# A change to a kernel

A Trainium2 kernel in Tile. Each change is traced through the code before it is run; then its result is given, and at the end why.

## The reference

~~~python
import numpy as np
import jax
import jax.numpy as jnp
def _softmax(x, axis=-1):
    return jax.nn.softmax(x, axis=axis)
def _gelu(x):
    return jax.nn.gelu(x, approximate=True)
def _silu(x):
    return jax.nn.silu(x)
def _sigmoid(x):
    return jax.nn.sigmoid(x)
def _layernorm(x, axis=-1, eps=1e-5):
    m = jnp.mean(x, axis=axis, keepdims=True)
    v = jnp.var(x, axis=axis, keepdims=True)
    return (x - m) / jnp.sqrt(v + eps)
def _scatter_add(tgt, idx, src, axis=0):
    return tgt.at[idx].add(src)
def _segment_sum(src, seg, n):
    return jax.ops.segment_sum(src, seg, n)
kernel_name = 'mk_conv_preact_d2_conv_nchw256_f8a961'
def setup_inputs(seed: int = 0):
    np.random.seed(seed)
    _w = jnp.asarray
    def _rec_inputs():
        import jax
        import jax.numpy as jnp
        _gk = jax.random.key(seed)
        x = -0.0002928 + 1 * jax.random.normal(jax.random.fold_in(_gk, 1), (4, 256, 64, 64), jnp.float32)
        return x
    x = _rec_inputs()
    def _L0_conv_setup():
        import jax, jax.numpy as jnp
        import numpy as np
        from jax import lax
        NUM_HEADS = 8
        HEAD_DIM = 32
        DIM = NUM_HEADS * HEAD_DIM
        SR = 2
        B, H, W = (4, 64, 64)
        key = jax.random.key(seed)
        ks = jax.random.split(key, 6)
        x = jax.random.normal(ks[0], (B, DIM, H, W), dtype=jnp.float32)
        Wq = jax.random.normal(ks[1], (DIM, DIM), dtype=jnp.float32) * (1.0 / np.sqrt(DIM))
        Wk = jax.random.normal(ks[2], (DIM, DIM, SR, SR), dtype=jnp.float32) * (1.0 / np.sqrt(DIM * SR * SR))
        Wv = jax.random.normal(ks[3], (DIM, DIM, SR, SR), dtype=jnp.float32) * (1.0 / np.sqrt(DIM * SR * SR))
        rel_h = jax.random.normal(ks[4], (1, NUM_HEADS, HEAD_DIM, 1, H // SR), dtype=jnp.float32)
        rel_w = jax.random.normal(ks[5], (1, NUM_HEADS, HEAD_DIM, W // SR, 1), dtype=jnp.float32)
        return {'x': x, 'Wq': Wq, 'Wk': Wk, 'Wv': Wv, 'rel_h': rel_h, 'rel_w': rel_w}
    _L0_conv_all = _L0_conv_setup()
    _L0_conv_in = {k: v for k, v in _L0_conv_all.items() if k in ('Wq', 'Wk', 'Wv', 'rel_h', 'rel_w', )}
    del _L0_conv_all
    def _L1_conv_setup():
        import jax, jax.numpy as jnp
        import numpy as np
        from jax import lax
        DIM = 256
        NUM_HEADS = 8
        AREA = 4
        HEAD_DIM = DIM // NUM_HEADS
        def _conv1x1(x, w, b):
            return jnp.einsum('bchw,oc->bohw', x, w) + b[None, :, None, None]
        def _dwconv7(x, w, b):
            y = lax.conv_general_dilated(x, w, window_strides=(1, 1), padding=[(3, 3), (3, 3)], dimension_numbers=('NCHW', 'OIHW', 'NCHW'), feature_group_count=x.shape[1])
            return y + b[None, :, None, None]
        key = jax.random.key(seed)
        ks = jax.random.split(key, 7)
        B, C, H, W = (4, DIM, 64, 64)
        x = jax.random.normal(ks[0], (B, C, H, W), dtype=jnp.float32)
        s = 0.02
        w_qkv = jax.random.normal(ks[1], (3 * C, C), dtype=jnp.float32) * s
        b_qkv = jnp.zeros((3 * C,), dtype=jnp.float32)
        w_pe = jax.random.normal(ks[2], (C, 1, 7, 7), dtype=jnp.float32) * s
        b_pe = jnp.zeros((C,), dtype=jnp.float32)
        w_proj = jax.random.normal(ks[3], (C, C), dtype=jnp.float32) * s
        b_proj = jnp.zeros((C,), dtype=jnp.float32)
        return {'x': x, 'w_qkv': w_qkv, 'b_qkv': b_qkv, 'w_pe': w_pe, 'b_pe': b_pe, 'w_proj': w_proj, 'b_proj': b_proj}
    _L1_conv_all = _L1_conv_setup()
    _L1_conv_in = {k: v for k, v in _L1_conv_all.items() if k in ('w_qkv', 'b_qkv', 'w_pe', 'b_pe', 'w_proj', 'b_proj', )}
    del _L1_conv_all
    return {
        "x": x,
        "L0_conv_Wq": _L0_conv_in["Wq"],
        "L0_conv_Wk": _L0_conv_in["Wk"],
        "L0_conv_Wv": _L0_conv_in["Wv"],
        "L0_conv_rel_h": _L0_conv_in["rel_h"],
        "L0_conv_rel_w": _L0_conv_in["rel_w"],
        "L1_conv_w_qkv": _L1_conv_in["w_qkv"],
        "L1_conv_b_qkv": _L1_conv_in["b_qkv"],
        "L1_conv_w_pe": _L1_conv_in["w_pe"],
        "L1_conv_b_pe": _L1_conv_in["b_pe"],
        "L1_conv_w_proj": _L1_conv_in["w_proj"],
        "L1_conv_b_proj": _L1_conv_in["b_proj"],
    }
def reference(x, L0_conv_Wq, L0_conv_Wk, L0_conv_Wv, L0_conv_rel_h, L0_conv_rel_w, L1_conv_w_qkv, L1_conv_b_qkv, L1_conv_w_pe, L1_conv_b_pe, L1_conv_w_proj, L1_conv_b_proj):
    import jax
    import jax.numpy as jnp
    def _L0_conv_ref(x, Wq, Wk, Wv, rel_h, rel_w):
        import jax, jax.numpy as jnp
        import numpy as np
        from jax import lax
        NUM_HEADS = 8
        HEAD_DIM = 32
        DIM = NUM_HEADS * HEAD_DIM
        SR = 2
        B, H, W = (4, 64, 64)
        b, c, h, w = x.shape
        nh, hd = (NUM_HEADS, HEAD_DIM)
        scale = hd ** (-0.5)
        dn = ('NCHW', 'OIHW', 'NCHW')
        q = jnp.einsum('oc,bchw->bohw', Wq, x).reshape(b, nh, hd, h * w)
        k = lax.conv_general_dilated(x, Wk, window_strides=(SR, SR), padding='VALID', dimension_numbers=dn).reshape(b, nh, hd, -1)
        v = lax.conv_general_dilated(x, Wv, window_strides=(SR, SR), padding='VALID', dimension_numbers=dn).reshape(b, nh, hd, -1)
        attn = jnp.einsum('bhdn,bhdm->bhnm', q, k)
        pos = (rel_h + rel_w).reshape(nh, hd, -1)
        attn = attn + jnp.einsum('bhdn,hdm->bhnm', q, pos)
        attn = jax.nn.softmax(attn * scale, axis=-1)
        out = jnp.einsum('bhdm,bhnm->bhdn', v, attn).reshape(b, c, h, w)
        return out
    def _L1_conv_ref(x, w_qkv, b_qkv, w_pe, b_pe, w_proj, b_proj):
        import jax, jax.numpy as jnp
        import numpy as np
        from jax import lax
        DIM = 256
        NUM_HEADS = 8
        AREA = 4
        HEAD_DIM = DIM // NUM_HEADS
        def _conv1x1(x, w, b):
            return jnp.einsum('bchw,oc->bohw', x, w) + b[None, :, None, None]
        def _dwconv7(x, w, b):
            y = lax.conv_general_dilated(x, w, window_strides=(1, 1), padding=[(3, 3), (3, 3)], dimension_numbers=('NCHW', 'OIHW', 'NCHW'), feature_group_count=x.shape[1])
            return y + b[None, :, None, None]
        B, C, H, W = x.shape
        N = H * W
        nh, hd, area = (NUM_HEADS, HEAD_DIM, AREA)
        Na = N // area
        Ba = B * area
        qkv = _conv1x1(x, w_qkv, b_qkv)
        qkv = qkv.reshape(B, 3 * C, N).transpose(0, 2, 1)
        qkv = qkv.reshape(Ba, Na, nh, 3, hd)
        q = qkv[:, :, :, 0, :]
        k = qkv[:, :, :, 1, :]
        v = qkv[:, :, :, 2, :]
        scale = jnp.asarray(hd, x.dtype) ** (-0.5)
        attn = jnp.einsum('bihd,bjhd->bhij', q, k) * scale
        attn = jax.nn.softmax(attn, axis=-1)
        out = jnp.einsum('bhij,bjhd->bihd', attn, v)
        out = out.reshape(B, N, C)
        v_full = v.reshape(B, N, C)
        out = out.reshape(B, H, W, C).transpose(0, 3, 1, 2)
        v_full = v_full.reshape(B, H, W, C).transpose(0, 3, 1, 2)
        out = out + _dwconv7(v_full, w_pe, b_pe)
        return _conv1x1(out, w_proj, b_proj)
    def _gn(v, G=32, eps=1e-5):
        B_, C_, H_, W_ = v.shape
        g = v.reshape(B_, G, C_ // G, H_, W_)
        m = jnp.mean(g, axis=(2, 3, 4), keepdims=True)
        s = jnp.var(g, axis=(2, 3, 4), keepdims=True)
        return ((g - m) / jnp.sqrt(s + eps)).reshape(v.shape)
    def _ln_c(v, eps=1e-6):
        m = jnp.mean(v, axis=1, keepdims=True)
        s = jnp.var(v, axis=1, keepdims=True)
        return (v - m) / jnp.sqrt(s + eps)
    def _ln_t(v, eps=1e-5):
        m = jnp.mean(v, axis=-1, keepdims=True)
        s = jnp.var(v, axis=-1, keepdims=True)
        return (v - m) / jnp.sqrt(s + eps)
    def _to_tokens(v):
        B_, C_, H_, W_ = v.shape
        return v.reshape(B_, C_, H_ * W_).transpose(0, 2, 1)
    def _from_tokens(t, like):
        B_, C_, H_, W_ = like.shape
        return t.transpose(0, 2, 1).reshape(B_, C_, H_, W_)
    x = x + _L0_conv_ref(_gn(x), L0_conv_Wq, L0_conv_Wk, L0_conv_Wv, L0_conv_rel_h, L0_conv_rel_w)
    x = x + _L1_conv_ref(_gn(x), L1_conv_w_qkv, L1_conv_b_qkv, L1_conv_w_pe, L1_conv_b_pe, L1_conv_w_proj, L1_conv_b_proj)
    return x
~~~

## The kernel

This version passes the check below. Parts that the changes do not touch are left out, as marked.

~~~python
from collections import deque
from contextlib import ExitStack
import concourse.bass as bass
import concourse.tile as tile
from concourse import mybir
from concourse.masks import make_identity
from concourse._compat import with_exitstack
FP = mybir.dt.float32
I32 = mybir.dt.int32
AF = mybir.ActivationFunctionType
ALU = mybir.AluOpType
AX = mybir.AxisListType
P = 128
B, C, HH, WW = 4, 256, 64, 64
N = HH * WW
CT = C // P
NH, HD = 8, 32
NAREA = 4
TA = N // NAREA
RA = HH // NAREA
MK = 1024
NKT = MK // P
CH = 512
NCH = N // CH
RC = CH // WW
HALO = 3
# ... lines 27 to 29 left out
XP = WW + 8
BAND = HH // 2 + 2 * HALO
BROWS = 42
# ... lines 33 to 58 left out
):
    nc = tc.nc
    V, S, G, T = nc.vector, nc.scalar, nc.gpsimd, nc.tensor
    const = ctx.enter_context(tc.tile_pool(name="const", bufs=1))
    pool = ctx.enter_context(tc.tile_pool(name="work", bufs=1))
    psum = ctx.enter_context(tc.tile_pool(name="psum", bufs=1, space=bass.MemoryType.PSUM))
    dram = ctx.enter_context(tc.tile_pool(name="dram", bufs=1, space=bass.MemoryType.DRAM))
    xv = x.rearrange("b (t p) n -> b p t n", p=P)
    ov = out.rearrange("b (t p) n -> b p t n", p=P)
    xmid = [[dram.tile([P, CT, CH], FP, name=f"xmid_{b}_{c}") for c in range(NCH)] for b in range(B)]
    attd = [[dram.tile([P, CT, CH], FP, name=f"attd_{b}_{c}") for c in range(NCH)] for b in range(B - 1)]
    vals = dram.tile([HH + 2 * HALO + BROWS - BAND, C, B, XP], FP, name="vals")
    conv = dram.tile([C, B, N], FP, name="conv")
    bands = dram.tile([C // TC, 9, BROWS + HH // 2 - 1, TC], FP, name="bands")
    def chunk_tile(name):
        return pool.tile([P, CT, CH], FP, tag="chunk", name=name, bufs=6)
# ... lines 75 to 81 left out
    wq0_sb = const.tile([P, CT, C], FP, name="wq0_sb")
    wk0_sb = const.tile([P, CT, 4, C], FP, name="wk0_sb")
    wv0_sb = const.tile([P, CT, 4, C], FP, name="wv0_sb")
    wqkv_sb = const.tile([P, CT, 3, C], FP, name="wqkv_sb")
    wp_sb = const.tile([P, CT, C], FP, name="wp_sb")
# ... lines 87 to 89 left out
    relh_sb = const.tile([P, CT, 32], FP, name="relh_sb")
    relw_sb = const.tile([P, CT, 32], FP, name="relw_sb")
    nc.sync.dma_start(relh_sb, relh.rearrange("(t p) j -> p t j", p=P))
    nc.sync.dma_start(relw_sb, relw.rearrange("(t p) j -> p t j", p=P))
    nc.sync.dma_start(wqkv_sb, wqkv.rearrange("(t p) k o -> p t k o", p=P))
    nc.sync.dma_start(wp_sb, wproj.rearrange("(t p) o -> p t o", p=P))
    bqkv_sb = const.tile([P, 3, CT], FP, name="bqkv_sb")
    nc.sync.dma_start(bqkv_sb, bqkv.rearrange("k (t p) -> p k t", p=P))
    bpe_sb = const.tile([P, CT], FP, name="bpe_sb")
    nc.sync.dma_start(bpe_sb, bpe.rearrange("(t p) -> p t", p=P))
    bproj_sb = const.tile([P, CT], FP, name="bproj_sb")
    nc.sync.dma_start(bproj_sb, bproj.rearrange("(t p) -> p t", p=P))
    bpv_sb = const.tile([P, CT], FP, name="bpv_sb")
    V.tensor_add(bpv_sb, bpe_sb, bqkv_sb[:, 2, :])
# ... lines 104 to 120 left out
    vouts = [const.tile([P, CT, RC, XP], FP, name=f"vout_{n}") for n in range(2)]
    for vout in vouts:
        G.memset(vout, 0.0)
    sums = const.tile([P, 2, len(BLOCKS) * UNITS], FP, name="sums")
    def product(out, lhsT, rhs, start, stop):
        for i in range(4):
            cols = slice(HD * i, HD * i + HD)
# ... lines 128 to 142 stand in the diff
            advance()
        return made[key]
    stats, norms = {}, {}
    def stats_of(key):
        if key not in stats:
            stats[key] = pool.tile([P, CT, NCH, 6], FP, tag="st", name=f"st_{key[0]}{key[1]}", bufs=2)
        return stats[key]
    def plan_norm(key, g, j):
        name = f"{key[0]}{key[1]}"
        made = {}
        def aggregate():
            for tag, cols in (("mv", 2), ("gmean", 1), ("dev", 1), ("gvar", 1)):
                shape = [P, CT, cols] if cols > 1 else [P, CT]
                made[tag] = pool.tile(shape, FP, tag=tag, name=f"{tag}_{name}", bufs=2)
            mv = made["mv"]
            for t in range(CT):
                V.bn_aggr(out=mv[:, t, :], in_=stats[key][:, t].rearrange("p c s -> p (c s)"))
        def means():
            mv, mean, dev = made["mv"], made["gmean"], made["dev"]
            ps = ps_pair(f"gm_{name}")[:, 0, :CT]
            T.matmul(ps, lhsT=gmat, rhs=mv[:, :, 0], start=True, stop=True)
            S.copy(mean, ps)
# ... lines 165 to 167 left out
        def variances():
            ps = ps_pair(f"gv_{name}")[:, 0, :CT]
            T.matmul(ps, lhsT=gmat, rhs=made["dev"], start=True, stop=True)
            S.activation(made["gvar"], ps, AF.Identity, bias=eps)
            norm = pool.tile([P, 2, CT], FP, tag="norm", name=f"norm_{name}", bufs=8)
            shift, rstd = norm[:, 0, :], norm[:, 1, :]
            G.tensor_tensor(rstd, made["gvar"], neghalf, ALU.pow)
            G.tensor_tensor(shift, made["gmean"], rstd, ALU.mult)
            G.tensor_scalar(shift, shift, -1.0, None, ALU.mult)
            norms[key] = shift, rstd
        at(g, j, aggregate)
        at(g, j + 1, means)
        at(g, j + 3, variances)
    def normalize(key, dst, src, t):
        shift, rstd = norms[key]
        S.activation(dst, src, AF.Identity, bias=shift[:, t : t + 1], scale=rstd[:, t : t + 1])
    qs, ks, vs, atts, dens, avs = {}, {}, {}, {}, {}, {}
    def k_tile(key):
        return pool.tile([P, 2, MK], FP, tag="k", name="k_" + "_".join(map(str, key)), bufs=2)
    def v_tile(key):
        return pool.tile([P, NKT, C], FP, tag="v", name="v_" + "_".join(map(str, key)), bufs=2)
    def scores(unit, j):
        q, k = unit[1](), unit[2]()
        p = [pool.tile([P, 2, CH], FP, tag="p", name="p", bufs=10) for _ in range(2)]
        pairs = [ps_pair("s"), ps_pair("s")]
        for h in range(4):
            rows = slice(HD * h, HD * h + HD)
            T.matmul(
                pairs[h // 2][:, h % 2, :], lhsT=k[rows, unit[0], j * P : (j + 1) * P], rhs=q[rows, :],
                start=True, stop=True,
            )
        for i in range(2):
            S.activation(p[i], pairs[i], AF.Exp, scale=SCALE)
        return p
    def weighted(unit, j, p, av):
        v = unit[3]()
        for h in range(4):
            T.matmul(
                av[HD * h : HD * h + HD, :], lhsT=v[:, j, unit[0] * P + HD * h : unit[0] * P + HD * h + HD],
# ... lines 207 to 213 stand in the diff
            )
    def divide(g, unit):
        den_sb = pool.tile([P, CH], FP, tag="den", name="den_sb", bufs=1)
        few = pool.tile([P, 2, CH // HD], FP, tag="few", name="few", bufs=2)
        rows = dram.tile([4, CH], FP, tag="rows", name=f"rows_{g}", bufs=4)
        S.copy(den_sb, dens.pop(g))
        if g == len(units) - 1:
            rb = pool.tile([P, CH], FP, tag="p", name="rb", bufs=10)
            V.reciprocal(rb, den_sb)
            V.tensor_mul(unit[4]()[:, unit[0], :], avs.pop(g), rb)
            V.tensor_reduce(sums[:, 0, g : g + 1], den_sb, AX.X, ALU.add)
            V.tensor_reduce(sums[:, 1, g : g + 1], rb, AX.X, ALU.add)
            return
        nc.sync.dma_start(rows, den_sb[0:P:HD, :])
        nc.sync.dma_start(few[:, 0, :], rows.rearrange("h (q n) -> (h q) n", n=CH // HD))
        made = {}
        def reciprocals():
            rb = made["rb"] = pool.tile([P, CH], FP, tag="rb", name="rb", bufs=1)
            recs = dram.tile([4, CH], FP, tag="recs", name=f"recs_{g}", bufs=4)
            V.reciprocal(few[:, 1, :], few[:, 0, :])
            V.tensor_reduce(sums[:, :, g], few, AX.X, ALU.add)
            nc.sync.dma_start(recs.rearrange("h (q n) -> (h q) n", n=CH // HD), few[:, 1, :])
            for h in range(4):
                nc.sync.dma_start(rb[HD * h : HD * h + HD, :], recs[h : h + 1, :].to_broadcast([HD, CH]))
        def multiply():
            V.tensor_mul(unit[4]()[:, unit[0], :], avs.pop(g), made["rb"])
        at(g + 1, 5, reciprocals)
        at(g + 2, 1, multiply)
    def att_of(key):
        if key not in atts:
            atts[key] = pool.tile([P, CT, CH], FP, tag="att", name="att_" + "_".join(map(str, key)), bufs=1)
        return atts[key]
    def plan_a(b, u, prep):
        key = ("A", b)
# ... lines 248 to 251 left out
        def add_stats(c):
            for t in range(CT):
                V.bn_stats(out=stats_of(key)[:, t, c, :], in_=seen[c][:, t, :])
        taps = {}
        def load(a):
            areas[a] = [first[2 * a + half] if b == 0 else load_chunk(b, 2 * a + half, "xa") for half in range(2)]
        def make_taps(a):
            h = pool.tile([P, CT, TA], FP, tag="h", name=f"taps_{b}_{a}", bufs=3)
            taps[a] = h.rearrange("p t (u w n) -> p t u w n", u=2, w=2)
            for half, part in enumerate(areas.pop(a)):
                pixels = part.rearrange("p t (i u j w) -> p t u w i j", u=2, w=2, j=32)
                for t in range(CT):
                    for i in range(2):
                        normalize(
                            key,
# ... lines 267 to 338 stand in the diff
            V.tensor_add(xcs[c], xcs[c], atts["A", b, c])
        def store_chunk(c):
            xc = xcs.pop(c)
            for t in range(CT):
                V.bn_stats(out=stats_of(("B", b))[:, t, c, :], in_=xc[:, t, :])
            nc.sync.dma_start(xmid[b][c], xc)
        for c in range(NCH):
# ... lines 346 to 352 stand in the diff
        return [
            (
                n % 2,
                lambda n=n: need(qs, ("A", b, n // 2))[:, n % 2, :],
                lambda: need(ks, key),
                lambda: need(vs, key),
                lambda n=n: att_of(("A", b, n // 2)),
# ... lines 360 to 362 left out
    def plan_b(b, u):
        key = ("B", b)
        hs = {}
        def load(a):
            hs[a] = pool.tile([P, CT, TA], FP, tag="h", name=f"h1_{b}_{a}", bufs=3)
            for half in range(2):
                nc.sync.dma_start(hs[a][:, :, half * CH : (half + 1) * CH], xmid[b][2 * a + half])
        def norm(a):
# ... lines 371 to 435 stand in the diff
            cv = chunk_tile(f"cv_{b}_{c}")
            nc.sync.dma_start(cv, conv[:, b, c * CH : (c + 1) * CH].rearrange("(t p) n -> p t n", p=P))
            att = None
            if b < B - 1:
                att = chunk_tile(f"at_{b}_{c}")
                nc.sync.dma_start(att, attd[b][c])
            rest[c] = cv, att
        def add_conv(c):
            cv, att = rest[c]
            if att is None:
# ... lines 446 to 470 stand in the diff
                at(g, j + 1, lambda c=c: store_att(c))
# ... lines 472 to 483 stand in the diff
                lambda n=n: need(qs, ("B", b, n // 2))[:, n % 2, :],
                lambda n=n: need(ks, ("B", b, n // 4)),
                lambda n=n: need(vs, ("B", b, n // 4)),
                lambda n=n: att_of(("B", b, n // 2)),
            )
            for n in range(UNITS)
        ]
    def plan_zeros(g):
        def zeros():
            zero = pool.tile([P, 8 * B * XP], FP, tag="rows", name="zero", bufs=2)
            V.memset(zero, 0.0)
            for lo, hi in ((0, 3), (67, 71), (71, 74)):
                nc.sync.dma_start(
                    vals[lo:hi].rearrange("r c b x -> (r c b x)").rearrange("(p n) -> p n", n=8 * B * XP),
                    zero[: (hi - lo) * C // 8],
# ... lines 499 to 501 left out
        def taps():
            tap = pool.tile([NTAP, C], FP, tag="cout", name="tap", bufs=2)
            nc.sync.dma_start(tap, wpe.rearrange("c k -> k c"))
            for n in range(7):
                nc.sync.dma_start(
                    bands[:, :7, BAND - 1 - n, :].rearrange("k x c -> x k c"),
                    tap[7 * n : 7 * n + 7, :].rearrange("x (k c) -> x k c", c=TC),
# ... lines 509 to 514 stand in the diff
            made["h"] = chunk_tile(f"hv_{b}_{c}")
            nc.sync.dma_start(made["h"], xmid[b][c])
# ... lines 517 to 551 stand in the diff
                    nc.sync.dma_start(
                        xs[s * BROWS : (s + 1) * BROWS, half].rearrange("p c b x -> p (c b x)")[:, : size - s],
                        bass.AP(
                            tensor=vals.tensor, offset=vals.offset + (1 - half) * (HH // 2) * row + n * size + s,
                            ap=[[row, BROWS], [1, size - s]],
                        ),
                    )
            k, part = divmod(4 * n, TC)
            if part == 0:
                band = band_tiles[k] = pool.tile([3 * BROWS, 3, HH // 2, TC], FP, tag="band", name=f"band_{k}", bufs=2)
                step = (BROWS + HH // 2 - 1) * TC
                for s in range(3):
                    nc.sync.dma_start(
                        band[s * BROWS : (s + 1) * BROWS].rearrange("p g y c -> p g (y c)"),
                        bass.AP(
                            tensor=bands.tensor, offset=bands.offset + (9 * k + s) * step,
                            ap=[[TC, BROWS], [3 * step, 3], [1, HH // 2 * TC]],
                        ),
# ... lines 570 to 576 stand in the diff
                        c = 2 * (m // 2) + i
                        T.matmul(
# ... lines 579 to 586 stand in the diff
                nc.sync.dma_start(
                    conv[4 * n + 2 * ch : 4 * n + 2 * ch + 2].rearrange("i b (y x) -> y (i b) x", x=WW),
                    out[HH * ch : HH * (ch + 1)],
# ... lines 590 to 596 stand in the diff
    ends = {}
    for i, (layer, b) in enumerate(BLOCKS):
        u = i * UNITS
        if layer == "A":
            units += plan_a(b, u, u - UNITS)
            ends[b] = u + UNITS
            plan_norm(("B", b), u + UNITS + 1, 7)
# ... lines 604 to 606 left out
    for b in range(B):
        for c in range(NCH):
            plan_values(b, c, ends[b] + 2.0 + (0.4 if b == B - 1 else 1.5) * c)
    for n in range(C // 4):
        plan_conv(n, begin + pace * n)
    later, now = {}, [0]
    def soon(steps, f):
# ... lines 614 to 622 stand in the diff
            advance()
    engines = mybir.EngineType
    ctx.enter_context(
        tc.manual_schedule(engines={engines.PE, engines.Activation, engines.DVE, engines.Pool, engines.SP})
    )
    def sum_up(g, j, ps):
        for i in range(2):
            if j:
                soon(1, lambda i=i: V.tensor_add(ps[0][i], ps[0][i], ps[j][i]))
        if j == NKT - 1:
            soon(2, lambda: divisors(g, ps[0]))
            soon(2, lambda: divide(g, units[g]))
    before = None
    last = len(units) * NKT
    while now[0] < last or plan or later or side:
        g, j = divmod(now[0], NKT)
        if now[0] < last:
            if j == 0:
# ... lines 641 to 655 stand in the diff
                av = psum.tile([P, CH], FP, tag="av", name="av", bufs=1)
            sum_up(g, j, ps)
            before = units[g], j, ps[j], av
        for f in later.pop(now[0], []):
            f()
# ... lines 661 to 665 left out
    ps = ps_pair("count")[0:1, 0, 0:1]
    T.matmul(ps, lhsT=least, rhs=ones[:, 0:1], start=True, stop=True)
    V.tensor_scalar(bad, ps, -1.0, float(P), ALU.mult, ALU.add)
class PairUnit:
    def __init__(self, group, qd, s):
        self.group, self.qd, self.s = group, qd, s
# ... lines 672 to 688 left out
):
    nc = tc.nc
    V, S, G, T = nc.vector, nc.scalar, nc.gpsimd, nc.tensor
    const = ctx.enter_context(tc.tile_pool(name="gconst", bufs=1))
    pool = ctx.enter_context(tc.tile_pool(name="gwork", bufs=1))
    psum = ctx.enter_context(tc.tile_pool(name="gpsum", bufs=1, space=bass.MemoryType.PSUM))
    xv = x.rearrange("b (t p) n -> b p t n", p=P)
    ov = out.rearrange("b (t p) n -> b p t n", p=P)
# ... lines 697 to 703 left out
    wq0_sb = const.tile([P, CT, C], FP, name="wq0_sb")
    wk0_sb = const.tile([P, CT, 4, C], FP, name="wk0_sb")
    wv0_sb = const.tile([P, CT, 4, C], FP, name="wv0_sb")
    wqkv_sb = const.tile([P, CT, 3, C], FP, name="wqkv_sb")
    wp_sb = const.tile([P, CT, C], FP, name="wp_sb")
# ... lines 709 to 711 left out
    relh_sb = const.tile([P, CT, 32], FP, name="relh_sb")
    relw_sb = const.tile([P, CT, 32], FP, name="relw_sb")
# ... lines 714 to 719 left out
    bqkv_sb = const.tile([P, 3, CT], FP, name="bqkv_sb")
# ... lines 721 to 723 left out
    bproj_sb = const.tile([P, CT], FP, name="bproj_sb")
# ... lines 725 to 744 left out
    def ps_small(name):
        return psum.tile([P, CH], FP, tag="m", name=name, bufs=1)
    def ps_wide(name):
        return psum.tile([P, 2, CH], FP, tag="s", name=name, bufs=3)
# ... lines 749 to 795 left out
        for kt in tiles:
# ... lines 797 to 801 left out
        for kt in range(NKT):
# ... lines 803 to 806 left out
    def spread_heads(tiles, cols, ps, bias):
        for i in range(4):
            dst = tiles[i % 2][64 * (i // 2) : 64 * (i // 2) + 32, cols]
            rows = slice(32 * i, 32 * i + 32)
# ... lines 811 to 816 left out
    def project_heads(tiles, cols, w, h, hcols, bias, name, wide=False):
        ps = ps_any(name, wide)
# ... lines 819 to 822 left out
        qt, half = n // 2, n % 2
# ... lines 824 to 836 left out
        V.tensor_reduce(u.nm, u.mx, AX.X, ALU.max, negate=True)
    def max_rows(u):
        ps = ps_small("nm_rows")
# ... lines 840 to 847 left out
    def probs(u, kt):
        s = ps_wide("s_exp")
        for i in range(2):
            rows = slice(64 * i, 64 * i + 33)
# ... lines 852 to 856 left out
        S.activation(p, s, AF.Exp, scale=SCALE)
# ... lines 858 to 911 left out
    def layer0(b, xs):
# ... lines 913 to 917 left out
        ks = [k_tiles(f"k0_{qd}") for qd in range(2)]
        v = v_tile(f"v0")
        for a in range(NAREA):
            h = pool.tile([P, CT, RP * WW], FP, tag="h", name=f"h_0kv_{a}", bufs=2)
            taps = h[:, :, :TA].rearrange("p t (u w n) -> p t u w n", u=2, w=2)
# ... lines 923 to 929 left out
            for qd in range(2):
# ... lines 931 to 940 left out
                for i in range(4):
                    rows = slice(32 * i, 32 * i + 32)
# ... lines 943 to 957 left out
        hs, qs, atts = {}, {}, {}
        def make_h(a):
            hs[a] = normed(xs, mean, rstd, a * RA, (a + 1) * RA, f"0_{a}")
        def make_q(g, wide=False):
            c, qd = g // 2, g % 2
            qs[g] = pair_tiles("q", CH, 4, f"q0_{g}")
            project_heads(
                qs[g], slice(0, CH), wq0_sb[:, :, qd * P : (qd + 1) * P], hs[c // 2],
                slice((c % 2) * CH, (c % 2 + 1) * CH), None, f"q0ps_{g}", wide,
            )
# ... lines 968 to 975 left out
        def finish(c):
            add_stats(st1, xs[c // 2], c // 2, c % 2)
# ... lines 978 to 981 left out
        side = {u: [] for u in range(2 * ngroups)}
# ... lines 983 to 995 left out
    def layer1(b, xs, st):
        mean, rstd = group_stats(st, f"1")
        hs, qs, ks, vs, atts, pads, accs = {}, {}, {}, {}, {}, {}, {}
# ... lines 999 to 1005 left out
        def make_q(g, wide=False):
            a, half, qd = g // 4, g // 2 % 2, g % 2
            qs[g] = pair_tiles("q", CH, 4, f"q1_{g}")
            project_heads(
                qs[g], slice(0, CH), wqkv_sb[:, :, 0, qd * P : (qd + 1) * P], hs[a],
                own(a, half * CH, CH), bqkv_sb[:, 0, qd : qd + 1], f"q1ps_{g}", wide,
            )
        def make_k(a, qd, half, wide=False):
            if half == 0:
                ks[a, qd] = k_tiles(f"k1_{a}_{qd}")
            project_heads(
                ks[a, qd], slice(half * CH, (half + 1) * CH), wqkv_sb[:, :, 1, qd * P : (qd + 1) * P],
                hs[a], own(a, half * CH, CH), bqkv_sb[:, 1, qd : qd + 1],
                f"k1ps_{a}_{qd}_{half}", wide,
            )
        def make_v(a, m, wide=False):
            if m == 0:
                vs[a] = v_tile(f"v1_{a}")
            ps = ps_any(f"v1ps_{a}_{m}", wide)
            for n in range(2):
                for t in range(CT):
                    T.matmul(
                        ps[:, n * C : (n + 1) * C], lhsT=hs[a][:, t, own(a, (2 * m + n) * P, P)],
                        rhs=wqkv_sb[:, t, 2, :], start=(t == 0), stop=(t == CT - 1),
                    )
            for n in range(2):
                V.tensor_add(
                    vs[a][:, 2 * m + n, :, 0::2, :], by_head_pairs(ps[:, n * C : (n + 1) * C]),
                    by_head_pairs(bv_bc),
                )
# ... lines 1036 to 1076 left out
        def finish(a, half):
            cols = slice(half * CH, (half + 1) * CH)
            for t in range(CT):
                acc = accs[a, t][:, cols]
                G.tensor_tensor(acc, acc, atts[2 * a + half][:, t, :], ALU.add)
            o = att_tile(f"o_{a}_{half}")
            for to in range(CT):
                ps = ps_small(f"ops_{a}_{half}_{to}")
                for t in range(CT):
                    T.matmul(
                        ps, lhsT=wp_sb[:, t, to * P : (to + 1) * P], rhs=accs[a, t][:, cols],
                        start=(t == 0), stop=(t == CT - 1),
                    )
                V.scalar_tensor_tensor(
                    o[:, to, :], ps, bproj_sb[:, to : to + 1], xs[a][:, to, cols], ALU.add, ALU.add
                )
            nc.sync.dma_start(
                ov[bass.ds(b, 1)].rearrange("o p t n -> p (o t) n")[:, :, a * TA + half * CH : a * TA + (half + 1) * CH], o
            )
# ... lines 1096 to 1102 left out
        side = {u: [] for u in range(2 * ngroups)}
# ... lines 1104 to 1124 left out
        for half in range(2):
# ... lines 1126 to 1130 left out
        for half in range(2):
# ... lines 1132 to 1135 left out
def two_attention_layers(tc: tile.TileContext, *args: bass.AP):
    nc = tc.nc
    with tc.tile_pool(name="verdict", bufs=1) as pool:
# ... lines 1139 to 1148 left out
):
# ... lines 1150 to 1168 left out
    args = [
        nc.dram_tensor(f"in_{k}", v.shape, mybir.dt.from_np(v.dtype), kind="ExternalInput").ap()
# ... lines 1171 to 1177 left out
~~~

## The check

Each version is built for the chip and then run in the instruction-level simulator with its race detector on. The run must end, and the outputs must be finite and agree with the reference within bounds. A version can fail by a data race, a semaphore race, a deadlock, NaN or inf, wrong values, a read of memory that it has not written, or a refusal by the build. The simulator fills memory that was never written with NaN and refuses most reads of bytes that still belong to an earlier tile. Tile gives a tile its slot at its first write; tiles of one tag take their slots in the order in which the code first writes them, while other ready work may be reordered; a deadlock over slots is found when the kernel is built.

## Change 1, to the kernel above

~~~diff
--- before.py
+++ after.py
@@ -128,15 +128,21 @@
             T.matmul(out[cols, :], lhsT=lhsT[:, cols], rhs=rhs, start=start, stop=stop)
     def ps_pair(name):
         return psum.tile([P, 2, CH], FP, tag="s", name=name, bufs=3)
+    def ps_side(name):
+        return psum.tile([P, CH], FP, tag="side", name=name, bufs=1)
     plan = {}
     def at(g, j, f):
         g, j = g + int(j // NKT), int(j % NKT)
         plan.setdefault((g, j), []).append(f)
     side = deque()
+    def task(parts, f, *args):
+        side.append([parts, f(*args)])
     def advance():
+        side[0][0] -= 1
         try:
-            next(side[0])
+            next(side[0][1])
         except StopIteration:
+            assert side[0][0] == 0
             side.popleft()
     def need(made, key):
         while key not in made:
@@ -207,7 +213,7 @@
                 rhs=p[h // 2][:, h % 2, :], start=(j == 0), stop=(j == NKT - 1),
             )
     def divisors(g, p):
-        dens[g] = psum.tile([P, CH], FP, tag="den", name="den", bufs=1)
+        dens[g] = ps_pair("den")[:, 0, :]
         for h in range(4):
             T.matmul(
                 dens[g][HD * h : HD * h + HD, :], lhsT=ones, rhs=p[h // 2][:, h % 2, :], start=True, stop=True,
@@ -267,72 +273,71 @@
                             taps[a][:, t, i, :, P * half : P * half + P].rearrange("p w (i j) -> p w i j", j=32),
                             pixels[:, t, i], t,
                         )
-        def make_k(a):
-            if a == 0:
+        def make_k(a, qd):
+            if "k" not in taps:
                 taps["k"] = k_tile(key)
-            k, ps = taps["k"], ps_pair(f"k0ps_{b}_{a}")
-            for qd in range(2):
-                for n in range(8):
-                    t, i, w = n // 4, n // 2 % 2, n % 2
-                    product(
-                        ps[:, qd, :256], lhsT=wk0_sb[:, t, 2 * i + w, qd * P : (qd + 1) * P],
-                        rhs=taps[a][:, t, i, w], start=(n == 0), stop=(n == 7),
-                    )
-                    if n == 3 or n == 7 and qd == 0:
-                        yield
-            S.copy(k[:, :, a * 256 : (a + 1) * 256], ps[:, :, :256])
+            k, ps = taps["k"], ps_side(f"k0ps_{b}_{a}_{qd}")[:, :256]
+            for n in range(8):
+                t, i, w = n // 4, n // 2 % 2, n % 2
+                product(
+                    ps, lhsT=wk0_sb[:, t, 2 * i + w, qd * P : (qd + 1) * P], rhs=taps[a][:, t, i, w],
+                    start=(n == 0), stop=(n == 7),
+                )
+                if n % 2 and n < 7:
+                    yield
+            S.copy(k[:, qd, a * 256 : (a + 1) * 256], ps)
             if a == NAREA - 1:
-                for qd in range(2):
-                    rows = k[:, qd, :].rearrange("p (i j) -> p i j", j=32)
-                    V.tensor_add(rows, rows, relh_sb[:, qd : qd + 1, :].to_broadcast([P, 32, 32]))
-                    V.tensor_add(rows, rows, relw_sb[:, qd, :].unsqueeze(2).to_broadcast([P, 32, 32]))
-                ks[key] = k
-        def make_v(a):
-            if a == 0:
+                rows = k[:, qd, :].rearrange("p (i j) -> p i j", j=32)
+                V.tensor_add(rows, rows, relh_sb[:, qd : qd + 1, :].to_broadcast([P, 32, 32]))
+                V.tensor_add(rows, rows, relw_sb[:, qd, :].unsqueeze(2).to_broadcast([P, 32, 32]))
+                if qd == 1:
+                    ks[key] = k
+        def make_v(a, m):
+            if "v" not in taps:
                 taps["v"] = v_tile(key)
-            v, ps = taps["v"], ps_pair(f"v0ps_{b}_{a}")
-            for m in range(2):
-                for n in range(8):
-                    t, i, w = n // 4, n // 2 % 2, n % 2
-                    product(
-                        ps[:, m, :C], lhsT=taps[a][:, t, i, w, m * P : (m + 1) * P],
-                        rhs=wv0_sb[:, t, 2 * i + w, :], start=(n == 0), stop=(n == 7),
-                    )
-                    if n == 3 or n == 7 and m == 0:
-                        yield
-            S.copy(v[:, 2 * a : 2 * a + 2, :], ps[:, :, :C])
-            if a == NAREA - 1:
+            v, ps = taps["v"], ps_side(f"v0ps_{b}_{a}_{m}")[:, :C]
+            for n in range(8):
+                t, i, w = n // 4, n // 2 % 2, n % 2
+                product(
+                    ps, lhsT=taps[a][:, t, i, w, m * P : (m + 1) * P], rhs=wv0_sb[:, t, 2 * i + w, :],
+                    start=(n == 0), stop=(n == 7),
+                )
+                if n % 2 and n < 7:
+                    yield
+            S.copy(v[:, 2 * a + m, :], ps)
+            if a == NAREA - 1 and m == 1:
                 vs[key] = v
         for c in range(NCH):
             at(prep + c // 2, 4 * (c % 2), lambda c=c: look(c))
             at(prep + c // 2, 4 * (c % 2) + 3, lambda c=c: add_stats(c))
         plan_norm(key, prep + 4, 1)
         for a in range(NAREA):
-            g = u - NAREA + a
-            at(g - 1, 2, lambda a=a: load(a))
-            at(g - 1, 5, lambda a=a: make_taps(a))
-            at(g, 0, lambda a=a: make_k(a))
-            at(g, 3, lambda a=a: make_v(a))
-        xcs, hqs = {}, {}
+            g = prep + 6 + 2.3 * a
+            at(0, int(NKT * (g - 0.8)), lambda a=a: load(a))
+            at(0, int(NKT * (g - 0.3)), lambda a=a: make_taps(a))
+            for n in range(2):
+                at(0, int(NKT * (g + 0.6 * n)), lambda a=a, n=n: task(4, make_k, a, n))
+                at(0, int(NKT * (g + 0.6 * n + 1.2)), lambda a=a, n=n: task(4, make_v, a, n))
+        xcs, hqs, made_q = {}, {}, {}
         def fetch(c):
             hqs[c] = load_chunk(b, c, "hq")
         def norm_chunk(c):
             for t in range(CT):
                 normalize(key, hqs[c][:, t, :], hqs[c][:, t, :], t)
-        def make_q(c):
-            hq = hqs.pop(c)
-            q = pool.tile([P, 2, CH], FP, tag="q", name=f"q0_{b}_{c}", bufs=2)
-            ps = ps_pair(f"q0ps_{b}_{c}")
-            for qd in range(2):
-                for t in range(CT):
-                    product(
-                        ps[:, qd, :], lhsT=wq0_sb[:, t, qd * P : (qd + 1) * P], rhs=hq[:, t, :],
-                        start=(t == 0), stop=(t == CT - 1),
-                    )
-                if qd == 0:
+        def make_q(c, qd):
+            if qd == 0:
+                made_q[c] = pool.tile([P, 2, CH], FP, tag="q", name=f"q0_{b}_{c}", bufs=2)
+            hq, ps = hqs[c], ps_side(f"q0ps_{b}_{c}_{qd}")
+            for t in range(CT):
+                product(
+                    ps, lhsT=wq0_sb[:, t, qd * P : (qd + 1) * P], rhs=hq[:, t, :], start=(t == 0), stop=(t == CT - 1)
+                )
+                if t == 0:
                     yield
-            S.copy(q, ps)
-            qs["A", b, c] = q
+            S.copy(made_q[c][:, qd, :], ps)
+            if qd == 1:
+                qs["A", b, c] = made_q.pop(c)
+                hqs.pop(c)
         def load_residual(c):
             xcs[c] = load_chunk(b, c, "xc")
         def add_residual(c):
@@ -346,7 +351,8 @@
             g = u + 2 * c
             at(g - 2, 4, lambda c=c: fetch(c))
             at(g - 1, 1, lambda c=c: norm_chunk(c))
-            at(g - 1, 4, lambda c=c: make_q(c))
+            for qd in range(2):
+                at(g - 1, 4, lambda c=c, qd=qd: task(2, make_q, c, qd))
             at(g + 2, 4, lambda c=c: load_residual(c))
             at(g + 3, 4, lambda c=c: add_residual(c))
             at(g + 3, 5, lambda c=c: store_chunk(c))
@@ -371,65 +377,64 @@
             for t in range(CT):
                 normalize(key, hs[a][:, t, :], hs[a][:, t, :], t)
         kvs = {}
-        def make_k(a, qd):
-            if qd == 0:
+        def make_k(a, qd, half):
+            if qd == 0 and half == 0:
                 kvs["k"] = k_tile(("B", b, a))
-            k, ps = kvs["k"], ps_pair(f"k1ps_{b}_{a}_{qd}")
-            for half in range(2):
-                for t in range(CT):
-                    product(
-                        ps[:, half, :], lhsT=wqkv_sb[:, t, 1, qd * P : (qd + 1) * P],
-                        rhs=hs[a][:, t, half * CH : (half + 1) * CH], start=(t == 0), stop=(t == CT - 1),
-                    )
-                if half == 0:
+            k, ps = kvs["k"], ps_side(f"k1ps_{b}_{a}_{qd}_{half}")
+            for t in range(CT):
+                product(
+                    ps, lhsT=wqkv_sb[:, t, 1, qd * P : (qd + 1) * P],
+                    rhs=hs[a][:, t, half * CH : (half + 1) * CH], start=(t == 0), stop=(t == CT - 1),
+                )
+                if t == 0:
                     yield
             S.activation(
-                k[:, qd, :].rearrange("p (h n) -> p h n", h=2), ps, AF.Identity, bias=bqkv_sb[:, 1, qd : qd + 1]
-            )
-            if qd == 1:
+                k[:, qd, half * CH : (half + 1) * CH], ps, AF.Identity, bias=bqkv_sb[:, 1, qd : qd + 1]
+            )
+            if qd == 1 and half == 1:
                 ks["B", b, a] = k
-        def make_v(a, half):
-            if half == 0:
+        def make_v(a, n):
+            if n == 0:
                 kvs["v"] = v_tile(("B", b, a))
-            v, ps = kvs["v"], ps_pair(f"v1ps_{b}_{a}_{half}").rearrange("p k (m c) -> p (k m) c", m=2)
-            for m in range(4):
-                kt = 4 * half + m
+            v, ps = kvs["v"], ps_side(f"v1ps_{b}_{a}_{n}").rearrange("p (m c) -> p m c", m=2)
+            for m in range(2):
+                kt = 2 * n + m
                 for t in range(CT):
                     product(
                         ps[:, m, :], lhsT=hs[a][:, t, kt * P : (kt + 1) * P],
                         rhs=wqkv_sb[:, t, 2, :], start=(t == 0), stop=(t == CT - 1),
                     )
-                if m == 1:
+                if m == 0:
                     yield
-            S.copy(v[:, 4 * half : 4 * half + 4, :], ps)
-            if half == 1:
+            S.copy(v[:, 2 * n : 2 * n + 2, :], ps)
+            if n == 3:
                 vs["B", b, a] = v
-        def make_q(c):
-            q = pool.tile([P, 2, CH], FP, tag="q", name=f"q1_{b}_{c}", bufs=2)
-            ps = ps_pair(f"q1ps_{b}_{c}")
-            for qd in range(2):
-                for t in range(CT):
-                    product(
-                        ps[:, qd, :], lhsT=wqkv_sb[:, t, 0, qd * P : (qd + 1) * P],
-                        rhs=hs[c // 2][:, t, (c % 2) * CH : (c % 2 + 1) * CH],
-                        start=(t == 0), stop=(t == CT - 1),
-                    )
-                if qd == 0:
+        def make_q(c, qd):
+            if qd == 0:
+                kvs["q"] = pool.tile([P, 2, CH], FP, tag="q", name=f"q1_{b}_{c}", bufs=2)
+            q, ps = kvs["q"], ps_side(f"q1ps_{b}_{c}_{qd}")
+            for t in range(CT):
+                product(
+                    ps, lhsT=wqkv_sb[:, t, 0, qd * P : (qd + 1) * P],
+                    rhs=hs[c // 2][:, t, (c % 2) * CH : (c % 2 + 1) * CH],
+                    start=(t == 0), stop=(t == CT - 1),
+                )
+                if t == 0:
                     yield
-            for qd in range(2):
-                S.activation(q[:, qd, :], ps[:, qd, :], AF.Identity, bias=bqkv_sb[:, 0, qd : qd + 1])
-            qs["B", b, c] = q
+            S.activation(q[:, qd, :], ps, AF.Identity, bias=bqkv_sb[:, 0, qd : qd + 1])
+            if qd == 1:
+                qs["B", b, c] = q
         for a in range(NAREA):
             g = u + 4 * a
             at(g - 6, 3, lambda a=a: load(a))
             at(g - 5, 2, lambda a=a: norm(a))
+            for n in range(4):
+                at(g - 4, 1 + 4 * n, lambda a=a, n=n: task(2, make_k, a, n // 2, n % 2))
+                at(g - 2, 1 + 3 * n, lambda a=a, n=n: task(2, make_v, a, n))
+        for c in range(NCH):
             for qd in range(2):
-                at(g - 4, 1 + 4 * qd, lambda a=a, qd=qd: make_k(a, qd))
-            for half in range(2):
-                at(g - 2 - half, 1, lambda a=a, half=half: make_v(a, 1 - half))
-        for c in range(NCH):
-            at(u + 2 * c - 1, 4, lambda c=c: make_q(c))
-        rest = {}
+                at(u + 2 * c - 1, 3, lambda c=c, qd=qd: task(2, make_q, c, qd))
+        rest, made_x = {}, {}
         def store_att(c):
             nc.sync.dma_start(attd[b][c], atts.pop(("B", b, c)))
         def load_rest(c):
@@ -446,25 +451,22 @@
                 att = atts["B", b, c]
             for t in range(CT):
                 V.scalar_tensor_tensor(cv[:, t, :], cv[:, t, :], bpv_sb[:, t : t + 1], att[:, t, :], ALU.add, ALU.add)
-        def project(c):
-            cv = rest.pop(c)[0]
-            ps = ps_pair(f"ops_{b}_{c}")
-            for to in range(CT):
-                for t in range(CT):
-                    product(
-                        ps[:, to, :], lhsT=wp_sb[:, t, to * P : (to + 1) * P], rhs=cv[:, t, :],
-                        start=(t == 0), stop=(t == CT - 1),
-                    )
-                if to == 0:
-                    xm = chunk_tile(f"xm_{b}_{c}")
-                    nc.sync.dma_start(xm, xmid[b][c])
+        def project(c, to):
+            cv, ps = rest[c][0], ps_side(f"ops_{b}_{c}_{to}")
+            if to == 0:
+                made_x[c] = chunk_tile(f"xm_{b}_{c}")
+                nc.sync.dma_start(made_x[c], xmid[b][c])
+            for t in range(CT):
+                product(
+                    ps, lhsT=wp_sb[:, t, to * P : (to + 1) * P], rhs=cv[:, t, :], start=(t == 0), stop=(t == CT - 1)
+                )
+                if t == 0:
                     yield
-            for to in range(CT):
-                S.activation(cv[:, to, :], ps[:, to, :], AF.Identity, bias=bproj_sb[:, to : to + 1])
-            soon(1, lambda: finish(c, cv, xm))
-        def finish(c, cv, xm):
-            V.tensor_add(xm, xm, cv)
-            nc.sync.dma_start(ov[b][:, :, c * CH : (c + 1) * CH], xm)
+            xm = made_x[c]
+            V.scalar_tensor_tensor(xm[:, to, :], ps, bproj_sb[:, to : to + 1], xm[:, to, :], ALU.add, ALU.add)
+            if to == 1:
+                rest.pop(c)
+                nc.sync.dma_start(ov[b][:, :, c * CH : (c + 1) * CH], made_x.pop(c))
         for c in range(NCH):
             g, j = u + 2 * c + 3, 2
             if b < B - 1:
@@ -472,12 +474,14 @@
                 g, j = 0, int(NKT * (late + spread * (b * NCH + c)))
             else:
                 at(g, j, lambda c=c: add_conv(c))
-                at(g, j, lambda c=c: project(c))
+                for to in range(CT):
+                    at(g, j, lambda c=c, to=to: task(2, project, c, to))
                 g, j = g - 1, 4
             at(g, j, lambda c=c: load_rest(c))
             if b < B - 1:
                 at(g, j + 4, lambda c=c: add_conv(c))
-                at(g, j + 5, lambda c=c: project(c))
+                for to in range(CT):
+                    at(g, j + 5, lambda c=c, to=to: task(2, project, c, to))
         return [
             (
                 n % 2,
@@ -509,6 +513,7 @@
                 )
         at(g, 0, zeros)
         at(g, 2, taps)
+    stored = {}
     def plan_values(b, c, start):
         made = {}
         def load():
@@ -517,35 +522,37 @@
         def norm():
             for t in range(CT):
                 normalize(("B", b), made["h"][:, t, :], made["h"][:, t, :], t)
-        def values():
-            h, vout = made.pop("h"), vouts[c % 2]
-            ps = ps_pair(f"vals_ps_{b}_{c}")
-            for t in range(CT):
-                for tt in range(CT):
-                    product(
-                        ps[:, t, :], lhsT=wqkv_sb[:, tt, 2, t * P : (t + 1) * P], rhs=h[:, tt, :],
-                        start=(tt == 0), stop=(tt == CT - 1),
+        def values(t):
+            h, vout = made["h"], vouts[c % 2]
+            ps = ps_side(f"vals_ps_{b}_{c}_{t}")
+            for tt in range(CT):
+                product(
+                    ps, lhsT=wqkv_sb[:, tt, 2, t * P : (t + 1) * P], rhs=h[:, tt, :],
+                    start=(tt == 0), stop=(tt == CT - 1),
+                )
+                if tt == 0:
+                    yield
+            S.activation(
+                vout[:, t, :, HALO : HALO + WW], ps.rearrange("p (r w) -> p r w", w=WW), AF.Identity,
+                bias=bqkv_sb[:, 2, t : t + 1],
+            )
+            if t == CT - 1:
+                stored[b, c] = True
+                for r in range(RC):
+                    nc.sync.dma_start(
+                        vals[HALO + HH - 1 - c * RC - r, :, b, :].rearrange("(t p) x -> p t x", p=P), vout[:, :, r, :]
                     )
-                if t == 0:
-                    yield
-            for t in range(CT):
-                S.activation(
-                    vout[:, t, :, HALO : HALO + WW], ps[:, t, :].rearrange("p (r w) -> p r w", w=WW), AF.Identity,
-                    bias=bqkv_sb[:, 2, t : t + 1],
-                )
-            for r in range(RC):
-                nc.sync.dma_start(
-                    vals[HALO + HH - 1 - c * RC - r, :, b, :].rearrange("(t p) x -> p t x", p=P), vout[:, :, r, :]
-                )
         when = int(start * NKT)
         at(0, when, load)
         at(0, when + 5, norm)
-        at(0, when + 7, values)
+        for t in range(CT):
+            at(0, when + 7, lambda t=t: task(2, values, t))
     band_tiles = {}
     def plan_conv(n, start):
         made = {}
         def load():
             row, size = C * B * XP, 4 * B * XP
+            need(stored, (B - 1, NCH - 1))
             made["x"] = xs = pool.tile([3 * BROWS, 2, 4, B, XP], FP, tag="rows", name=f"rows_{n}", bufs=2)
             for half in range(2):
                 for s in range(3):
@@ -570,7 +577,7 @@
                     )
         def convolve():
             xs, (k, part) = made.pop("x"), divmod(4 * n, TC)
-            ps = ps_pair(f"conv_ps_{n}")[:, 0, :].rearrange("p (i b x) -> p i b x", i=2, b=B)
+            ps = ps_side(f"conv_ps_{n}").rearrange("p (i b x) -> p i b x", i=2, b=B)
             for i in range(2):
                 for g in range(3):
                     for m in range(4):
@@ -579,8 +586,8 @@
                             ps[HD * m : HD * m + HD, i], lhsT=band_tiles[k][:, g, :, part + c],
                             rhs=xs[:, m % 2, c, :, 3 * g : 3 * g + WW], start=(g == 0), stop=(g == 2),
                         )
-                if i == 0:
-                    yield
+                    if (i, g) in ((0, 1), (1, 0)):
+                        yield
             out = pool.tile([P, 2 * B, WW], FP, tag="cout", name=f"cout_{n}", bufs=2)
             S.copy(out, ps.rearrange("p i b x -> p (i b) x"))
             for ch in range(2):
@@ -590,7 +597,7 @@
                 )
         when = int(start * NKT)
         at(0, when, load)
-        at(0, when + 4, convolve)
+        at(0, when + 4, lambda: task(3, convolve))
     begin, pace = 70.5, 0.6
     late, spread = begin + pace * (C // 4) + 1.5, 0.6
     units = []
@@ -614,9 +621,7 @@
         later.setdefault(now[0] + steps, []).append(f)
     def do(g, j):
         for f in plan.pop((g, j), []):
-            task = f()
-            if task is not None:
-                side.append(task)
+            f()
     for g, j in sorted(k for k in plan if k[0] < 0):
         do(g, j)
         while side:
@@ -641,15 +646,15 @@
                 ps = {}
             ps[j] = scores(units[g], j)
         do(g, j)
-        rooms = (0, 2, 3, 4, 5, 6, 7) if begin < g < late else (0, 2, 4, 5, 7)
-        for _ in range((j in rooms or len(side) > 2) + (len(side) > 4)):
-            if side:
-                advance()
         if before is not None:
             weighted(*before)
             if j == 0:
                 avs[g - 1] = pool.tile([P, CH], FP, tag="av", name="av_sb", bufs=2)
                 S.copy(avs[g - 1], before[3])
+        if j == 7: print("QL", g, sum(n for n, _ in side), file=__import__("sys").stderr)
+        waiting = sum(n for n, _ in side)
+        for _ in range(min(waiting, 1 + (waiting > 12) + (waiting > 24) - (j == 1))):
+            advance()
         before = None
         if now[0] < last:
             if j == 0:
~~~

### Trace

1. Hunks in order.
   - `ps_side` adds PSUM tag "side", 1 slot of [P, CH].
   - `task`/`advance` put a part count beside each generator.
   - `divisors` moves from tag "den" to half of an "s" pair.
   - `plan_a`: `make_k`, `make_v` and `make_q` are split per qd or m onto "side"; taps are paced at `prep + 6 + 2.3 * a`.
   - `plan_b`: `make_k`, `make_v`, `make_q` and `project` are split; `xm` is written by one `V.scalar_tensor_tensor` from PSUM.
   - `plan_values`: `values(t)` plus a `stored` dict. `plan_conv`: `need(stored, ...)`, side bank, three parts.
   - `do` only calls. The advance block now follows `weighted`'s place in the loop and prints "QL".

2. PSUM space. "s" is [P, 2, 512] fp32, 4 KiB, two banks, times 3 = 6. "av" is 1 bank and "side" is 1 bank. The total is 8, and "den" gave up the bank that "side" takes. The ninth bank would only appear if an unprinted line still used "den"; no printed line does.

3. Part counts, since `assert side[0][0] == 0` stops the build on a miscount.
   - A `make_k`/`make_v`: yields at n = 1, 3, 5, so 4 `next` calls; `task(4, ...)`.
   - A `make_q`, B `make_k`, `make_q`, `project`, `values`: one yield at t (or tt) = 0; `task(2, ...)`.
   - B `make_v`: yield at m = 0 only; 2.
   - `convolve`: yields after (0,1) and (1,0), inside the g loop; 3.
   All counts reach 0 on StopIteration.

4. Accumulation in the single side bank. Does one group's start clear another that is open? The Trainium skill's PSUM page says `first_mm` clears bits over the bank in the written quadrants. `product` writes four disjoint quadrants. In B `make_v`, m = 0 finishes t = 0, 1 before m = 1 starts, so its data stays. In `convolve`, i = 0 ends at g = 2 before i = 1 begins. Only `side[0]` is advanced, so no second task opens the bank. Closed.

5. Slot wait on "side" with one buffer. Task n+1's first matmul waits for task n's reader: `S.copy`, `S.activation` or the V op, issued when task n ends, before the next task's code. Every reader precedes the next writer in code. For the V reader, `xm` must already be loaded; its DMA is issued at `to == 0`, before the matmuls.

6. `dens[g] = ps_pair("den")[:, 0, :]`. At j = 1 of the next unit, `scores` takes two pairs, their Exps are issued, then `divisors` writes a third pair and `divide` issues `S.copy(den_sb, dens.pop(g))` at once. The following scores wait on Exp or that copy, both already queued. On the last unit too, the copy comes before `V.reciprocal(rb, den_sb)`. No cycle.

7. A block, key and value. For the first block prep = -16 if UNITS is 16 (that definition is left out). `variances` lands at -12 + 4 steps, `make_taps(0)` at -10.3, so `norms[key]` exists. Taps follow at -8, -5.7, -3.4; the last `make_v(3, 1)` is at -1.3, before unit 0. `int(j // NKT)` floors negatives properly. Taps live about 2.1 units plus queue delay at a pace of 2.3, within "h" bufs=3. For a = 3, qd = 0, the relh/relw adds touch only `k[:, 0, :]`, whose four 256-column parts are queued earlier in FIFO; `ks[key]` appears after qd = 1. `v[:, 2 * a + m, :]` covers 0..7.

8. B block. k: n = 0..3 gives (0,0), (0,1), (1,0), (1,1), covering both 512 halves of both qd. v: `2 * n : 2 * n + 2` covers kt 0..7. `kvs["q"]` is set at qd 0 and used by qd 1 before the next c. q's two tasks come at j = 3 before its unit; if late, `need` drains the FIFO up to them. hs[a] is loaded at g-6 and last read near g+1 to g+3, while a+3 loads at g+6: slots suffice.

9. Operands of the new V op: one input in PSUM (`ps`), `xm` and `bproj_sb` in SBUF, fp32 output to SBUF. The Trainium skill's PSUM page allows at most one PSUM tensor input for VectorE. Legal. Values: ps + bias + xm, the same sum as before.

10. "chunk", 6 slots, the suspicion worth most: can `xm` need a seventh while V waits for it? Late loads come every 4.8 steps from step 883, with `project` 5 steps later. B3's own loads come every 16 steps from 916 (taking block order A0..A3, B0..B3; BLOCKS is left out). Without the drains of `need`, the part queue sits at about 10 to 24. At step 957: cv13, cv14, cv15, att15, B3's cv, then xm13 = 6. At 967: cv15, cv16, cv17, att17, B3's cv, xm15 = 6. At 969 att18 would be a seventh, but xm15 is already issued, and the second matmul of project 15 frees cv15 without SP. At 974 and 986: again 6 with xm. So xm always finds a slot in this worse count. `need(qs)` at steps 0 and 16 mod 32 drains the queue further, which lowers it. The margin is thin, though no cycle shows.

11. `values` at a 3.2-step pace: loads 528, 531, ..., 550, tasks 7 later. By 550, c = 0..2 have finished (c2 about 549), so about 5 chunks are live. No xm is in that stretch, and release comes from T alone.

12. `need(stored, (B - 1, NCH - 1))`: values(3, 7) is queued at step 557, the first conv load is at 564, so the key is in the FIFO and `advance` cannot meet an empty deque. The `vals` writes are issued before the `vals` reads in code. With the queue now longer, this line keeps that order.

13. Advance count: at j = 1 with a short queue it is 0, harmless. After `last` the loop still runs while `side` is nonempty. The print only writes to stderr.

14. Weighing: no certain fault. The riskiest access is `xm` entering "chunk" during the late projections; the line that closes it is `nc.sync.dma_start(made_x[c], xmid[b][c])`, issued before the matmuls with at most five others live in the count above. The forecast is a pass, with a slot deadlock as the remaining possibility.

Verdict before the run: it passes the check (chance of passing: 77 in 100).

### Result

The version passed the check.

## Why change 1 passed

A near version produced NaN or inf:

~~~text
NonfiniteError: vals_126 has 2304 nan elements, 4.761904761904762%
~~~

From that version to this one:

~~~diff
--- before.py
+++ after.py
@@ -514,4 +514,5 @@
         at(g, 0, zeros)
         at(g, 2, taps)
+    stored = {}
     def plan_values(b, c, start):
         made = {}
@@ -537,4 +538,5 @@
             )
             if t == CT - 1:
+                stored[b, c] = True
                 for r in range(RC):
                     nc.sync.dma_start(
@@ -551,4 +553,5 @@
         def load():
             row, size = C * B * XP, 4 * B * XP
+            need(stored, (B - 1, NCH - 1))
             made["x"] = xs = pool.tile([3 * BROWS, 2, 4, B, XP], FP, tag="rows", name=f"rows_{n}", bufs=2)
             for half in range(2):
@@ -649,4 +652,5 @@
                 avs[g - 1] = pool.tile([P, CH], FP, tag="av", name="av_sb", bufs=2)
                 S.copy(avs[g - 1], before[3])
+        if j == 7: print("QL", g, sum(n for n, _ in side), file=__import__("sys").stderr)
         waiting = sum(n for n, _ in side)
         for _ in range(min(waiting, 1 + (waiting > 12) + (waiting > 24) - (j == 1))):
~~~

The easiest break was the DRAM order on `vals`. `values` runs as side tasks, while `plan_conv`'s `load` runs straight from `do`. For image 3, chunk 7, the load is planned at step 550 and both `values` tasks at 557; the first convolution load is at 564. With at most 12 parts waiting, the loop's own `advance` runs once per step and not at j = 1 (step 561), so from 557 to 563 it covers six parts, beside what `need(qs)` drains at step 560. The chunk needs four, so more than two parts ahead that `need(qs)` does not drain leaves its DMAs uncoded when `vals` is read. Tile can order a read only after writes already in the code.

`need(stored, (B - 1, NCH - 1))` drains the FIFO first. `stored[b, c] = True` stands just before the DMA loop in the same generator part, so all eight row writes are issued before `need` looks again.

The near version lacks these lines. Its 2304 NaN elements equal 8 rows × 4 channels × 72, one image's chunk; 2304 / 4.7619% = 48384 = 42 × 1152, one s = 0 read. Chunk 7 fills rows 3 to 10, all inside the half = 1 read of rows 0 to 41, so the missing chunk is likely (3, 7). The rule comes from the code and the message. In the earlier kernel, where a chunk's `values` was one task of two parts, only the pace of the drain and the timing protected the read, with no explicit line.

On a chip. No chip run of this version is shown, and a pass in the simulator leaves that open.

The trace in hindsight. The forecast was right. Step 12 decided it: it gave 557 against 564 and named the `need` line that "keeps that order", though without counting the parts drained between. Step 14 ranked the "chunk" slots above this access; the near version's message shows that the `vals` order was the place that really broke. Step 10's queue of "about 10 to 24" and step 11's finish of chunk 2 at "about 549" are estimates, and steps 7 and 10 to 12, like the step numbers 550 and 557 above, rest on the left-out UNITS and BLOCKS. The pass settles that building finds no slot deadlock over "chunk", "side" or the third "s" pair, and that the part counts of step 3 meet the assert.

To carry over. When producers of a DRAM tile move into a paced task queue while its reader is issued at a fixed step, count the parts that can drain before that step, and look for a line that forces the last write into the code before the first read.
